# A change to a kernel

A Trainium2 kernel in Tile for eight cores. Each change is traced through the code before it is run; then its result is given, and at the end why.

## The inputs

From the reference program:

~~~python
kernel_name = 'mk_decoder_postln_d1_seqx_r8_68d850'
~~~

The reference program's inputs, by name, type and shape, before any split over the cores:

~~~text
x: bfloat16 [64, 64, 128]
ctx_768: bfloat16 [64, 64, 96]
L0_attn_g1: bfloat16 [128]
L0_attn_Wq: bfloat16 [1024, 128]
L0_attn_Wkv: bfloat16 [128, 128]
L0_attn_Wout: bfloat16 [128, 1024]
L0_attn_g2: bfloat16 [128]
L0_xattn_Wq: bfloat16 [128, 1024]
L0_xattn_Wk: bfloat16 [96, 1024]
L0_xattn_Wv: bfloat16 [96, 1024]
L0_xattn_Wo: bfloat16 [1024, 128]
L0_xattn_bo: bfloat16 [128]
L0_ffn_Wr: bfloat16 [8, 128]
L0_ffn_br: bfloat16 [8]
L0_ffn_Wl1: bfloat16 [8, 128, 512]
L0_ffn_bl1: bfloat16 [8, 512]
L0_ffn_Wl2: bfloat16 [8, 256, 128]
L0_ffn_bl2: bfloat16 [8, 128]
L0_ffn_biases_N: bfloat16 [8]
~~~

## The kernel

This version passes the check below. Parts that the changes do not touch are left out, as marked.

~~~python
import numpy as np
import ml_dtypes
from contextlib import ExitStack
from concourse import mybir, bass
from concourse.kernels.custom_comms.mesh import tile_mesh_allgather_device
BF = mybir.dt.bfloat16
FH = mybir.dt.float16
F32 = mybir.dt.float32
AF = mybir.ActivationFunctionType
OP = mybir.AluOpType
AX = mybir.AxisListType
ET = mybir.EngineType
ALL = ("core_a", "core_b", "hbm")
G = 4
HP = 8
MASK = -30000.0
SC2 = 2.0 ** 20
NBANK = 7
POOL0 = 4.5
ORDER = [(int(w[:-1]), w[-1]) for w in """
    7D 5D 8D 6D 9A 10A 51D 53D 52D 0P 54D 12D 11D 13P 1D 14D 47G 21P 55A 56A 15P 58D 57D 59P 22A 24P 23G 16A 60D 93G 25D 38P 39A 17D
    26D 18P 70P 19A 20A 40P 64P 4G 41D 71D 65A 67P 68A 97P 98D 27P 28D 42A 29A 30A 99P 66D 31D 61P 32D 72G 100A 69D 43A 44D 33P 35D
    62A 63A 34D 45A 36D 101G 102G 103G 113P 84P 85A 104G 73P 114A 94P 95A 86P 87D 88A 46G 74D 75A 76A 37D 96A 179P 180D 89A 48P 49A
    50A 192P 219P 193D 181P 182A 232P 77D 90D 183G 194P 91A 78D 79P 92A 184G 220D 195A 196G 221P 222A 223G 197G 233D 234P 235A 135P
    80D 81D 125P 121P 136A 141P 82D 185D 122A 142A 198D 126A 331P 319P 117P 118A 186D 145P 146A 2P 236G 237G 332D 333P 320D 321P 322A
    115P 199D 116A 224G 3D 83D 187G 200G 225D 238D 239D 143P 226D 188P 240D 369P 370D 323G 324D 334A 127P 201P 189A 144A 357P 202D
    128A 371P 190P 325D 227G 241P 203P 358D 372A 228P 335G 336G 191A 204A 326D 359P 242D 360A 327D 328S 373G 374G 123P 243P 337D 205P
    229D 230P 338D 244A 339D 375D 124A 206D 231A 207D 209A 361G 362G 210A 133P 376D 208D 131P 377D 134A 137P 138A 112G 119P 363D 211D
    245P 364D 365G 212D 329P 330A 340S 246D 213D 214A 247D 129P 106G 139P 120D 249A 215A 248D 216D 341P 250A 251D 378S 252D 342A 153P
    165P 217P 218D 343P 130A 259P 140A 253D 254A 255A 256G 110G 132D 379P 269P 344D 155P 166A 260D 380A 345D 347A 270D 348A 366S 367P
    346D 257P 258D 261P 271P 349D 350D 289P 368A 381P 299P 272A 273G 274G 351D 290D 382D 383D 262A 263G 300D 352A 264G 275D 384D 291P
    353A 276D 175P 385A 386A 387D 277D 278S 292A 293G 161P 388D 176A 265D 389D 266D 294D 301P 302A 267D 303D 159P 295D 154A 390A 304D
    354G 157P 391A 158A 151P 147P 296D 355P 356A 395P 305D 160A 156A 392G 393P 108G 149P 297D 394A 436P 405P 268S 306D 396D 152A 111G
    307D 148A 425P 150A 437D 406D 397P 398A 105G 438P 426D 298S 439A 399D 162A 400G 279P 280D 407P 408A 440D 441G 427P 308S 309P 428A
    281D 282D 283G 401D 402D 409G 457A 442D 284G 429D 430G 310D 311D 173P 177P 169P 312D 285D 167P 178A 163P 286P 313G 164A 443D 171P
    172A 431D 444D 445P 432D 314G 168A 315D 316P 287A 433D 434P 174A 435A 288D 318D 474P 475A 410G 496P 317D 403G 404S 458P 170A 107G
    411D 412D 505P 506A 446D 413D 459D 460D 461D 462D 414S 463D 501P 447P 464D 465A 448D 487P 488A 466D 449D 467D 478P 479A 109G 492P
    493A 450D 451G 502A 452G 483P 470P 471D 472P 473D 415P 416D 468P 497A 417D 418D 480P 484A 419G 453D 494P 495D 481A 476P 498P 469A
    420G 477D 499A 507P 454P 456A 508A 489P 485P 482G 510P 511P 421D 422P 423D 455A 500G 503P 490A 424A 486D 512P 504D 528P 529D 491D
    530D 544P 531D 532D 545A 575P 576A 566P 557P 558A 533D 534D 513P 514P 567A 509D 515P 516P 536D 535A 537D 548P 549A 517P 518P 519D
    521D 520D 571P 522D 572A 540P 523G 541D 542P 562P 543D 553P 554A 546P 550P 524G 525D 555P 526D 547D 551A 527G 563A 568P 569A 538P
    564P 577P 559P 539D 580P 560A 581P 578A 573P 556D 593A 565D 552G 582P 561D 583P 584P 574D 585P 579D 570G 586P 587P 588P 591D 589D
    592D 590D 594A 595A 597D 596D 598G
""".split()]
ACTX = (1, 3, 5, 7)
RPRIO = 200
SPLITS = ((0, 256), (256, 256))
PE, ACT, DVE, POOL, SPQ = "PE", "ACT", "DVE", "POOL", "SPQ"
SPQ0 = 26.0
DMAU = ('s20', 's21', 's30', 's31', 'c00', 'c01', 'c10', 'c11', 'c20', 'c21')
C_ID, C_MQ, C_SE, C_PQ, C_SQ, CW = 0, 128, 192, 704, 960, 1984
def input_shard_spec():
    return {
        "x": (ALL, None, None),
        "ctx_768": (ALL, None, None),
        "L0_xattn_Wq": (None, ALL),
        "L0_xattn_Wk": (None, ALL),
        "L0_xattn_Wv": (None, ALL),
        "L0_xattn_Wo": (ALL, None),
    }
def _consts():
    c = np.zeros((128, CW), np.float32)
    p = np.arange(128)
    h2 = p // 64
    c[:, 0:128] = np.eye(128)
    i64 = p % 64
    c[:, C_MQ:C_MQ + 64] = np.where(np.arange(64)[None, :] > i64[:, None], MASK, 0.0)
    c[:, C_SE:C_SE + 512] = (p % 32)[:, None] == (np.arange(512) // 64)[None, :]
    for t in range(8):
        c[:, C_PQ + 32 * t:C_PQ + 32 * t + 32] = (np.arange(32)[None, :] % 16) == 2 * t + h2[:, None]
        c[:, C_SQ + 128 * t:C_SQ + 128 * t + 128] = SC2 ** 0.5 * ((p[:, None] % 16) == 2 * t + h2[None, :])
    return c.astype(np.float16)
def _consts_bf():
    c = np.zeros((128, 257), np.float32)
    p = np.arange(128)
    c[:, 0:128] = np.eye(128)
    c[:, 128:256] = (p[:, None] // 64) == (p[None, :] // 64)
    c[:, 256] = -1.0 * ((p % 32) >= 16)
    return c.astype(ml_dtypes.bfloat16)
class Bank:
    psum = True
    def __init__(self, name, dt=F32, cls=None):
        self.name, self.dt, self.cls, self.users, self.left, self.t = name, dt, cls, 0, 0, None
    def __getitem__(self, k):
        return self.t[k]
class Lazy:
    psum = False
    def __init__(self, mk, cls):
        self.mk, self.t, self.cls, self.users, self.left = mk, None, cls, 0, 0
    def __getitem__(self, k):
        if self.t is None:
            self.t = self.mk()
        return self.t[k]
class Plan:
    HOP, SAME = 0.2, 0.12
    FILLT = 0.109
    FILL = 0.8
    RES = 0.3
    QUOTA = dict(pm=4, bg=2, pq=3, ffn=5, ex=6, pn=6, pT=6, hs=6, hs2=6, q2s=6, sa=10, ge=10, tb=4)
    def __init__(self):
        self.ops = []
        self.writers = {}
    def load(self, key, t):
        self.writers.setdefault(key, []).append(("t", t))
    def op(self, engs, fn, r=(), w=(), banks=(), prio=None, lat=0.0, ty=(0, 0)):
        if isinstance(engs, tuple):
            engs = [engs]
        deps, t0 = [], 0.0
        for k in r:
            assert k in self.writers, k
            for x in self.writers[k]:
                if isinstance(x, tuple):
                    t0 = max(t0, x[1])
                else:
                    deps.append(x)
        i = len(self.ops)
        for b in banks:
            b.users += 1
        self.ops.append(dict(engs=engs, fn=fn, deps=deps, t0=t0, banks=banks, prio=i if prio is None else prio, lat=lat, ty=ty,
                             name=w[0] if w else ""))
        for k in w:
            self.writers.setdefault(k, []).append(i)
        return i
    def chain(self, eng, steps, r=(), w=(), banks=(), prio=None):
        i = None
        for n, (cost, fn) in enumerate(steps):
            last = n == len(steps) - 1
            key = f"chain{len(self.ops)}"
            i = self.op((eng, cost), lambda e, fn=fn: fn(), r=r, w=w if last else [key], banks=banks, prio=prio)
            r = [key]
        return i
    def replay(self, alloc, warm):
        ops = self.ops
        free = {PE: 0.0, ACT: 0.0, DVE: 0.0, POOL: POOL0, SPQ: SPQ0}
        end, eng_of, last, last_ty = {}, {}, 1.0, 0
        slots = dict.fromkeys(range(NBANK), 0.0)
        assert sorted(i for i, _ in ORDER) == list(range(len(ops)))
        for i, c in ORDER:
            o = ops[i]
            e = {"P": PE, "A": ACT, "D": DVE, "G": POOL, "S": SPQ}[c]
            s = max([free[e], o["t0"]] + [end[d] + ((0.0 if e == PE else self.SAME) if eng_of[d] == e else self.HOP) for d in o["deps"]])
            cost = dict(o["engs"])[e]
            if e == PE:
                if o["ty"][0] != last_ty:
                    cost += self.FILLT
                last_ty = o["ty"][1]
            o["start"], o["eng"], o["cost"] = s, e, cost
            free[e], end[i], eng_of[i] = s + cost, s + cost + o["lat"], e
            if e == PE:
                warm(int((s - last) / (0.32 if s < 3.0 else 0.43) if s < 6.0 else (s - last) * self.FILL / 0.27 if s < 20.0 else max(0.0, s - last - 0.15) / 0.27))
                last = s + cost
            for b in o["banks"]:
                if b.left == b.users and b.psum:
                    b.slot = min((t, k) for k, t in slots.items())[1]
                    del slots[b.slot]
                    b.t = alloc(b)
                b.left -= 1
            o["fn"](e)
            for b in o["banks"]:
                if b.left == 0 and b.psum:
                    slots[b.slot] = end[i]
        return max(end.values())
    def run(self, alloc, warm):
        ops = self.ops
        free = {PE: 0.0, ACT: 0.0, DVE: 0.0, POOL: POOL0, SPQ: SPQ0}
        banks = [0.0] * NBANK
        for o in ops:
            for b in o["banks"]:
                b.left = b.users
        if ORDER:
            return self.replay(alloc, warm)
        end, eng_of = {}, {}
        held = dict.fromkeys(self.QUOTA, 0)
        todo = set(range(len(ops)))
        last_ty = 0
        order = []
        while todo:
            cand = []
            for i in todo:
                o = ops[i]
                if any(d not in end for d in o["deps"]):
                    continue
                new = [b for b in o["banks"] if b.left == b.users]
                np_ = sum(b.psum for b in new)
                if np_ > len(banks) or any(b.cls and held[b.cls] >= self.QUOTA[b.cls] for b in new):
                    continue
                bt = sorted(banks)[np_ - 1] + self.HOP if np_ else 0.0
                opts = []
                for e, c in o["engs"]:
                    if e == PE and o["ty"][0] != last_ty:
                        c = c + self.FILLT
                    s = max([free[e], o["t0"], bt] + [end[d] + ((0.0 if e == PE else self.SAME) if eng_of[d] == e else self.HOP) for d in o["deps"]])
                    opts.append((round(s + (c - o["engs"][0][1]), 2), e, c, s))
                k, e, c, s = min(opts)
                cand.append(((k, o["prio"], i), i, e, c, s, new))
            best = min(cand)[:] if cand else None
            if best is not None:
                _, i, e, c, s, new = best
                for x in sorted(cand, key=lambda x: x[0][1:]):
                    if x[2] == e and x[0][1] < best[0][1] and x[4] < s + self.RES * c:
                        best = x
                        break
            assert best is not None, "out of banks"
            _, i, e, c, s, new = best
            todo.remove(i)
            o = ops[i]
            o["start"], o["eng"], o["cost"] = s, e, c
            if e == PE:
                last_ty = o["ty"][1]
            free[e] = s + c
            end[i] = s + c + o["lat"]
            eng_of[i] = e
            banks.sort()
            for b in new:
                if b.psum:
                    banks.pop(0)
                if b.cls:
                    held[b.cls] += 1
            for b in o["banks"]:
                b.left -= 1
                if b.left == 0:
                    if b.psum:
                        banks.append(end[i])
                    if b.cls:
                        held[b.cls] -= 1
            order.append((i, e, new, s))
        last = 1.0
        for i, e, new, s in order:
            if e == PE:
                warm(int((s - last if s < 20.0 else max(0.0, s - last - 0.5)) * self.FILL / 0.27))
                last = s + dict(ops[i]["engs"])[PE]
            for b in new:
                if b.psum:
                    b.slot, b.t = 0, None
                    b.t = alloc(b)
            ops[i]["fn"](e)
        return max(end.values())
def pe_t(*cols):
    return 0.01 + sum(max(c, 64) for c in cols) / 1930.0
def kernel(tc, ins, outs):
    nc = tc.nc
    out = outs[0]
    groups = [list(range(8))]
    V, S, T, P = nc.vector, nc.scalar, nc.tensor, nc.gpsimd
    ENG = {PE: T, ACT: S, DVE: V, POOL: P}
    with ExitStack() as es:
# ... lines 247 to 251 left out
        wtile = cp.tile([128, 512], BF, name="wtile")
        V.memset(wtile[:], 0.0)
        kbd = cp.tile([128, 8, 2, 64], FH, name="kbd")
        V.memset(kbd[:], 0.0)
        vbd = cp.tile([128, 8, 2, 64], FH, name="vbd")
        V.memset(vbd[:], 0.0)
        wbank = pw_.tile([128, 512], F32, name="wbank")
        def warm(k):
            for _ in range(k):
                T.matmul(wbank[:], lhsT=wtile[:, 0:128], rhs=wtile[:], start=True, stop=True)
        pl = Plan()
        def alloc(b):
            return pb.tile([128, 512 if b.dt == F32 else 1024], b.dt, tag=f"bank{b.slot}", name=b.name)
        def sb_(name, shape, dt):
            return cp.tile(shape, dt, name=name)
# ... lines 267 to 290 left out
        P.dma_start(out=xq[:], in_=ins["L0_xattn_Wq"][:, :])
        xkv = sb_("xkv", [96, 2, 128], BF)
        P.dma_start(out=xkv[:, 0, :], in_=ins["L0_xattn_Wk"][:, :])
        P.dma_start(out=xkv[:, 1, :], in_=ins["L0_xattn_Wv"][:, :])
        xo = sb_("xo", [128, 128], BF)
        P.dma_start(out=xo[:], in_=ins["L0_xattn_Wo"][:, :])
# ... lines 297 to 331 left out
        def tmp(shape, dt, nm="t"):
            uid[0] += 1
            return sb_(f"{nm}{uid[0]}", shape, dt)
        def rot(shape, dt, tag, bufs):
            return Lazy(lambda: wk.tile(shape, dt, tag=tag, name=tag, bufs=bufs), tag if tag in pl.QUOTA else None)
        def copy(e, dst, src):
            if e == ACT:
                S.copy(dst, src)
            else:
                ENG[e].tensor_copy(dst, src)
        def rstd_op(var_fn, n, r, w):
            rs = tmp([128, n], F32, "rs")
            lv = tmp([128, n], F32, "lv")
            s1 = {ACT: lambda: S.activation(lv[:], var_fn(), AF.Ln, bias=epst[:]),
                  POOL: lambda: P.tensor_scalar(lv[:], var_fn(), 1e-5, None, OP.add)}
            s2 = {ACT: lambda: S.activation(rs[:], lv[:], AF.Exp, scale=-0.5),
                  POOL: lambda: P.tensor_tensor(rs[:], lv[:], half[:, 0:n], OP.pow)}
            return rs, lambda e, prio=None: pl.chain(e, [(0.19 if e == ACT else 0.18, s1[e]), (0.1 if e == ACT else 0.35 + 0.16 * n, s2[e])],
                                                     r=r, w=w, prio=prio)
# ... lines 351 to 374 left out
            def f(e):
                for j, g in enumerate(gs):
                    T.transpose(bk[:, 128 * j:128 * j + 128], xn[:, g, :], ident)
# ... lines 378 to 381 left out
        def prep_rows():
            bk, bk1 = Bank("pg"), Bank("pr", BF)
            pl.op((PE, 0.1), lambda e: T.matmul(bk[:, 0:1], lhsT=grow[:], rhs=ones1[:, 0:1], start=True, stop=True), r=["g1", "zero"], w=["pg"], banks=[bk])
            pl.op((DVE, 0.07), lambda e: V.tensor_copy(g1c[:], bk[:, 0:1]), r=["pg"], w=["g1c"], banks=[bk])
            pl.op((PE, 0.1), lambda e: T.transpose(bk1[:, 0:8], rows[:], identb[0:8, 0:8]), r=["rows", "cb"], w=["prows"], banks=[bk1], prio=1300)
            pl.op((DVE, 0.07), lambda e: V.tensor_copy(wrT[:], bk1[:, 0:8]), r=["prows"], w=["wrT"], banks=[bk1], prio=1300)
            pl.op((POOL, 0.1), lambda e: P.tensor_copy(cneg[:], cb[:, 256:257]), r=["cb"], w=["cneg"])
# ... lines 389 to 407 left out
            def f(e):
                for a in range(2):
                    P.tensor_copy(xnD[:, bs, a, :], xnT[:, 256 * hf:256 * hf + 256].rearrange("p (b j) -> p b j", b=4))
            pl.op((POOL, 0.67), f, r=[f"xnT{hf}"], w=[f"xnD{hf}"])
            bk = Bank("pv")
            def f(e):
                for b in range(4):
                    T.matmul(bk[:, 64 * b:64 * b + 64], lhsT=xnD[:, 4 * hf + b].rearrange("p a j -> p (a j)"), rhs=wkvT[:, 2, :], start=True, stop=True)
# ... lines 416 to 426 left out
                def f(e, u=u, bq=bq):
                    for i in range(2):
                        T.matmul(bq[:, 256 * i:256 * i + 256], lhsT=wqT[:, 0, 256 * u + 128 * i:256 * u + 128 * i + 128], rhs=xnT[:, hs], start=True, stop=True)
# ... lines 430 to 441 left out
            def f(e):
                for t in range(HP):
                    for b in range(4):
                        T.matmul(pnq[32 * b:32 * b + 32, 0:64], lhsT=ch[:, C_PQ + 32 * t:C_PQ + 32 * t + 32],
                                 rhs=q2s[t // 2][:, t % 2, 64 * b:64 * b + 64], start=(t == 0), stop=(t == HP - 1), tile_position=(0, 32 * b))
# ... lines 447 to 454 left out
            def f(e):
                for t in range(HP):
                    for b in range(4):
                        r = slice(32 * b, 32 * b + 32)
                        T.matmul(pRs[b][:, 64 * t:64 * t + 64], lhsT=ch[r, C_SQ + 128 * t:C_SQ + 128 * t + 128],
                                 rhs=rq[r, :], start=True, stop=True, tile_position=(32 * b, 0))
            pl.op((PE, pe_t(600)), f, r=[f"rq{hf}", "csq"], w=[f"pRq{hf}"], banks=pRs, ty=(3, 3))
            for b in range(4):
                def f(e, b=b):
                    sl = (slice(None), slice(None), slice(256 * hf + 64 * b, 256 * hf + 64 * b + 64))
                    V.tensor_tensor(qh[sl], q_sb[sl], pRs[b][:].rearrange("p (t i) -> p t i", t=HP), OP.mult)
# ... lines 466 to 470 left out
        AB = sb_("AB", [128, 8, 512], FH)
        bk = Bank("pt", BF)
        def f(e, bk=bk):
            T.transpose(bk[:, 0:128], xq[:], identb)
            T.transpose(bk[:, 128:224], xkv[:, 0, :], identb[0:96, 0:96])
            T.transpose(bk[:, 256:352], xkv[:, 1, :], identb[0:96, 0:96])
        pl.op((PE, pe_t(128, 96, 96)), f, r=["xw", "cb"], w=["pt"], banks=[bk], prio=903)
        def f(e, bk=bk):
            if e == ACT:
                S.activation(xT[:, 0, :], bk[:, 0:128], AF.Copy, scale=0.125)
            else:
                V.tensor_scalar(xT[:, 0, :], bk[:, 0:128], 0.125, None, OP.mult)
            copy(e, xT[:, 1:3, 0:96], bk[:, 128:384].rearrange("p (a c) -> p a c", a=2)[:, :, 0:96])
        pl.op([(ACT, 0.45), (DVE, 0.35)], f, r=["pt"], w=["xT"], banks=[bk], prio=904)
        bks = [Bank("pab0"), Bank("pab1")]
        def f(e, bks=bks):
            for h in range(2):
                r = slice(64 * h, 64 * h + 64)
                T.matmul(bks[h][0:96, 0:128], lhsT=xT[r, 1, 0:96], rhs=xT[r, 0, :], start=True, stop=True)
                T.matmul(bks[h][0:96, 128:256], lhsT=xT[r, 2, 0:96], rhs=xo[r, :], start=True, stop=True)
        pl.op((PE, pe_t(512)), f, r=["xT", "xw"], w=["pab"], banks=bks, prio=905, ty=(4, 4))
        def f(e, bks=bks):
            for h in range(2):
                copy(e, mineAB[0:96, h:4:2, :], bks[h][0:96, 0:256].rearrange("p (a c) -> p a c", a=2))
        pl.op([(ACT, 0.56), (DVE, 0.7)], f, r=["pab", "zero"], w=["mineAB"], banks=bks, prio=906)
        def f(e):
            for i, t in enumerate((wqT[0:1, 0, 0:1], wkvT[0:1, 0, 0:1], wkvT[0:1, 1, 0:1], woT[0:1, 0, 0:1])):
                P.tensor_copy(seen[:, i:i + 1], t)
# ... lines 499 to 503 left out
        def f(e):
            P.memset(w1[:, 0, 0:1], 0.0)
            P.memset(w2[:, 0, 0, 0:1], 0.0)
            P.memset(w1b[:, 0, 0:1], 0.0)
            nc.sync.dma_start(out=w1b[127:128, :, :], in_=zt[:, :].rearrange("a (n h) -> a n h", n=8))
            nc.sync.dma_start(out=w1[0:127, :, :], in_=ins["L0_ffn_Wl1"].rearrange("n d h -> d n h")[0:127])
            nc.sync.dma_start(out=w1[127:128, :, :], in_=ins["L0_ffn_bl1"].rearrange("(a n) h -> a n h", a=1))
            nc.sync.dma_start(out=w1b[0:127, :, :], in_=ins["L0_ffn_Wl1"].rearrange("n d h -> d n h")[127:128].to_broadcast([127, 8, 512]))
            nc.sync.dma_start(out=w2[:], in_=ins["L0_ffn_Wl2"].rearrange("n (c p) d -> p n c d", p=128))
# ... lines 513 to 518 left out
        def f(e, bk=bk):
            for g in range(G):
                T.transpose(bk[0:96, 128 * g:128 * g + 128], ctx[:, g, :], identb)
# ... lines 522 to 546 left out
            def f(e):
                v = lambda a: a.rearrange("p (h j b) -> p h j b", h=8, b=2)
                ENG[e].tensor_tensor(v(pn[:]), v(ex[:]), r8[:].unsqueeze(2).to_broadcast([128, 8, 32, 2]), OP.mult)
# ... lines 550 to 555 left out
            def f(e):
                for t in range(4):
                    T.transpose(bt[:, 128 * t:128 * t + 128], pn[:, 128 * t:128 * t + 128], ident)
# ... lines 559 to 565 left out
            def front(e):
                T.matmul(pm[:], lhsT=ident, rhs=maskq.unsqueeze(1).to_broadcast([128, 8, 64]), start=True, stop=False, skip_group_check=True)
                for t in range(4):
                    for b2 in range(2):
                        T.matmul(pm[64 * b2:64 * b2 + 64, 128 * t:128 * t + 128],
                                 lhsT=qh[:, 4 * k + t, 128 * g + 64 * b2:128 * g + 64 * b2 + 64],
                                 rhs=kbd[:, 2 * g + b2].rearrange("p h j -> p (h j)"), start=False, stop=True, skip_group_check=True)
            pT = softmax(nm, 2 * g + k, pm, [f"qh{g}", f"kbd{g // 2}", "ch"], front, 0.109 + pe_t(768), (0, 1))
            po = Bank("po")
            def f(e):
                for b2 in range(2):
                    T.matmul(po[:].rearrange("p (t i) -> p t i", t=4)[:, :, 64 * b2:64 * b2 + 64],
                             lhsT=vbd[:, 2 * g + b2].rearrange("p h j -> p (h j)"),
                             rhs=pT[:].rearrange("p (t i) -> p t i", t=4)[:, :, 64 * b2:64 * b2 + 64], start=True, stop=True,
                             skip_group_check=True)
# ... lines 581 to 588 left out
        def stats(src):
            st = tmp([128, 6], F32, "st")
            mv = tmp([128, 2], F32, "mv")
            return mv, [(0.2, lambda: V.bn_stats(st[:], src())), (0.08, lambda: V.bn_aggr(mv[:], st[:]))]
# ... lines 593 to 611 left out
            def f(e):
                for t in range(HP):
                    T.matmul(py[:, 0:128], lhsT=oT[g][t // 4][:, 128 * (t % 4):128 * (t % 4) + 128], rhs=woT[:, t, :],
                             start=(t == 0), stop=(t == HP - 1))
# ... lines 616 to 629 left out
        Z = sb_("Z", [128, HP, 8, 2, 64], FH)
        VW = sb_("VW", [128, 8, HP, 128], FH)
        def z_prep(t, prio):
            for h in range(2):
                bz = Bank("pz", cls="bg")
                pl.op((PE, pe_t(512)), lambda e, bz=bz, h=h: T.matmul(bz[:], lhsT=AB[0:96, t, 128 * h:128 * h + 128], rhs=ctxT[:], start=True, stop=True),
                      r=["AB", "ctxT"], w=[f"pz{t}{h}"], banks=[bz], prio=prio)
                pl.op([(ACT, 0.48), (DVE, 0.6)], lambda e, bz=bz, h=h: copy(e, Z[:, t, :, h, :], bz[:].rearrange("p (b j) -> p b j", b=8)),
                      r=[f"pz{t}{h}"], w=[f"Z{t // 4}"], banks=[bz], prio=prio)
        def vw_prep(b, prio):
            for k in range(2):
                bz = Bank("pvw", cls="bg")
                def f(e, k=k, bz=bz):
                    for h in range(2):
                        T.matmul(bz[64 * h:64 * h + 64, :], lhsT=ctxT[:, 64 * b:64 * b + 64],
                                 rhs=AB[0:96, 4 * k:4 * k + 4, 256 + 128 * h:384 + 128 * h], start=True, stop=True)
                pl.op((PE, pe_t(512)), f, r=["AB", "ctxT"], w=[f"pvw{b}{k}"], banks=[bz], prio=prio, ty=(1, 1))
                pl.op([(ACT, 0.48), (DVE, 0.6)], lambda e, bz=bz, k=k: copy(e, VW[:, b, 4 * k:4 * k + 4, :], bz[:].rearrange("p (t o) -> p t o", t=4)),
                      r=[f"pvw{b}{k}"], w=[f"VW{b // 2}"], banks=[bz], prio=prio)
        pN = [[None, None] for _ in range(G)]
        def cross_unit(g, k):
            nm = f"c{g}{k}"
            pm = Bank("pm", cls="pm")
            def front(e):
                for b2 in range(2):
                    T.matmul(pm[64 * b2:64 * b2 + 64, :], lhsT=x1T[g][:, 64 * b2:64 * b2 + 64],
                             rhs=Z[:, 4 * k:4 * k + 4, 2 * g + b2].rearrange("p t h j -> p t (h j)"), start=True, stop=True)
            pN[g][k] = softmax(nm, 8 + 2 * g + k, pm, [f"x1T{g}", f"Z{k}"], front, pe_t(512), (1, 1))
        def cross_out(g):
            py = Bank("py")
            def f(e):
                T.matmul(py[:, 0:128], lhsT=ones1[:], rhs=bor[:, 0:128], start=True, stop=False, skip_group_check=True)
                for t in range(HP):
                    for b2 in range(2):
                        T.matmul(py[64 * b2:64 * b2 + 64, 0:128],
                                 lhsT=pN[g][t // 4][:, 128 * (t % 4) + 64 * b2:128 * (t % 4) + 64 * b2 + 64],
                                 rhs=VW[:, 2 * g + b2, t, :], start=False, stop=(t == HP - 1), skip_group_check=True)
# ... lines 667 to 676 left out
        def self_group(g):
            for k in range(2):
                self_unit(g, k)
            self_out(g)
        def cross_group(g):
            for k in range(2):
                cross_unit(g, k)
            cross_out(g)
# ... lines 685 to 695 left out
            def f(e, bs=bs, gs=gs):
                T.matmul(bs[:, 0:8 * len(gs)], lhsT=ones1[:], rhs=bor[:, 128:136].unsqueeze(1).to_broadcast([1, len(gs), 8]), start=True, stop=False, skip_group_check=True)
                for j, g in enumerate(gs):
                    T.matmul(bs[:, 8 * j:8 * j + 8], lhsT=x2Ta[:, 128 * g:128 * g + 128], rhs=wrT[:], start=False, stop=True, skip_group_check=True)
# ... lines 700 to 718 left out
            def f(e, be=be, ew=ew, m=m):
                for j in range(m):
                    T.transpose(be[0:8, 128 * j:128 * j + 128], ew[:, j, :], ident)
# ... lines 722 to 728 left out
                def f(e, bE=bE, x0=x0, per=per, ew=ew, m=m, n=n):
                    for i in range(per):
                        for j in range(m):
                            T.transpose(bE[:, n * i + 128 * j:n * i + 128 * j + 128], ew[:, j, x0 + i:x0 + i + 1].to_broadcast([128, 128]), ident)
# ... lines 733 to 741 left out
                def f(e, x=x, ba=ba, lo=lo, n=n):
                    for c in range(2):
                        T.matmul(ba[:, n * c:n * c + n], lhsT=w1a[:, x, 128 * c:128 * c + 128], rhs=x2To[:, lo:lo + n], start=True, stop=True, skip_group_check=True)
# ... lines 745 to 747 left out
                def f(e, x=x, bb=bb, lo=lo, n=n, x2w=x2wA):
                    for c in range(2):
                        T.matmul(bb[:, n * c:n * c + n], lhsT=w1a[:, x, 256 + 128 * c:384 + 128 * c], rhs=x2w[:, x, lo:lo + n], start=True, stop=True, skip_group_check=True)
# ... lines 751 to 763 left out
            def f(e, py=py, m=m, lo=lo, n=n, ewT=ewT):
                for j in range(m):
                    T.matmul(py[:, 128 * j:128 * j + 128], lhsT=ewT[:, j:n:m], rhs=bl2[:], start=(j == 0), stop=False, skip_group_check=True)
                for j in range(m):
                    T.matmul(py[:, 128 * j:128 * j + 128], lhsT=x2Ta[:, lo + j:lo + n:m], rhs=ident, start=False, stop=False, skip_group_check=True)
# ... lines 769 to 771 left out
                def f(e, py=py, x=x, m=m, n=n, ge=gts[x]):
                    for j in range(m):
                        for c in range(2):
                            T.matmul(py[:, 128 * j:128 * j + 128], lhsT=ge[:, c, j:n:m], rhs=w2[:, x, c, :], start=False,
                                     stop=(x == 7 and c == 1), skip_group_check=True)
# ... lines 777 to 796 left out
            def f(e, si=si, ev=ev, mine=mine, lo=lo, n=n, m=m):
                if si == 0 and DMAU:
                    for g in range(G):
                        P.tensor_copy(seen[:, 4 + g:5 + g], x2[g][0:1, 0:1])
                tile_mesh_allgather_device(tc, ev[:], mine[:].rearrange("p g f -> p (g f)"), "R p f -> S p R f", replica_groups=groups)
                of = out.rearrange("b s d -> (b s) d").rearrange("(r k) d -> r k d", r=8)[:, lo:lo + n, :].rearrange("r (p m) d -> p r m d", m=m)
                nc.sync.dma_start(out=of, in_=ev[:].rearrange("p r (m d) -> p r m d", m=m))
# ... lines 804 to 808 left out
~~~

## The check

Each version is built for the chip and then run in the instruction-level simulator with its race detector on. The run must end, and the outputs must be finite and agree with the reference within bounds. A version can fail by a data race, a semaphore race, a deadlock, NaN or inf, wrong values, a read of memory that it has not written, or a refusal by the build. The simulator fills memory that was never written with NaN and refuses most reads of bytes that still belong to an earlier tile. Tile gives a tile its slot at its first write; tiles of one tag take their slots in the order in which the code first writes them, while other ready work may be reordered; a deadlock over slots is found when the kernel is built.

## Change 1, to the kernel above

~~~diff
--- before.py
+++ after.py
@@ -17,31 +17,7 @@
 SC2 = 2.0 ** 20
 NBANK = 7
 POOL0 = 4.5
-ORDER = [(int(w[:-1]), w[-1]) for w in """
-    7D 5D 8D 6D 9A 10A 51D 53D 52D 0P 54D 12D 11D 13P 1D 14D 47G 21P 55A 56A 15P 58D 57D 59P 22A 24P 23G 16A 60D 93G 25D 38P 39A 17D
-    26D 18P 70P 19A 20A 40P 64P 4G 41D 71D 65A 67P 68A 97P 98D 27P 28D 42A 29A 30A 99P 66D 31D 61P 32D 72G 100A 69D 43A 44D 33P 35D
-    62A 63A 34D 45A 36D 101G 102G 103G 113P 84P 85A 104G 73P 114A 94P 95A 86P 87D 88A 46G 74D 75A 76A 37D 96A 179P 180D 89A 48P 49A
-    50A 192P 219P 193D 181P 182A 232P 77D 90D 183G 194P 91A 78D 79P 92A 184G 220D 195A 196G 221P 222A 223G 197G 233D 234P 235A 135P
-    80D 81D 125P 121P 136A 141P 82D 185D 122A 142A 198D 126A 331P 319P 117P 118A 186D 145P 146A 2P 236G 237G 332D 333P 320D 321P 322A
-    115P 199D 116A 224G 3D 83D 187G 200G 225D 238D 239D 143P 226D 188P 240D 369P 370D 323G 324D 334A 127P 201P 189A 144A 357P 202D
-    128A 371P 190P 325D 227G 241P 203P 358D 372A 228P 335G 336G 191A 204A 326D 359P 242D 360A 327D 328S 373G 374G 123P 243P 337D 205P
-    229D 230P 338D 244A 339D 375D 124A 206D 231A 207D 209A 361G 362G 210A 133P 376D 208D 131P 377D 134A 137P 138A 112G 119P 363D 211D
-    245P 364D 365G 212D 329P 330A 340S 246D 213D 214A 247D 129P 106G 139P 120D 249A 215A 248D 216D 341P 250A 251D 378S 252D 342A 153P
-    165P 217P 218D 343P 130A 259P 140A 253D 254A 255A 256G 110G 132D 379P 269P 344D 155P 166A 260D 380A 345D 347A 270D 348A 366S 367P
-    346D 257P 258D 261P 271P 349D 350D 289P 368A 381P 299P 272A 273G 274G 351D 290D 382D 383D 262A 263G 300D 352A 264G 275D 384D 291P
-    353A 276D 175P 385A 386A 387D 277D 278S 292A 293G 161P 388D 176A 265D 389D 266D 294D 301P 302A 267D 303D 159P 295D 154A 390A 304D
-    354G 157P 391A 158A 151P 147P 296D 355P 356A 395P 305D 160A 156A 392G 393P 108G 149P 297D 394A 436P 405P 268S 306D 396D 152A 111G
-    307D 148A 425P 150A 437D 406D 397P 398A 105G 438P 426D 298S 439A 399D 162A 400G 279P 280D 407P 408A 440D 441G 427P 308S 309P 428A
-    281D 282D 283G 401D 402D 409G 457A 442D 284G 429D 430G 310D 311D 173P 177P 169P 312D 285D 167P 178A 163P 286P 313G 164A 443D 171P
-    172A 431D 444D 445P 432D 314G 168A 315D 316P 287A 433D 434P 174A 435A 288D 318D 474P 475A 410G 496P 317D 403G 404S 458P 170A 107G
-    411D 412D 505P 506A 446D 413D 459D 460D 461D 462D 414S 463D 501P 447P 464D 465A 448D 487P 488A 466D 449D 467D 478P 479A 109G 492P
-    493A 450D 451G 502A 452G 483P 470P 471D 472P 473D 415P 416D 468P 497A 417D 418D 480P 484A 419G 453D 494P 495D 481A 476P 498P 469A
-    420G 477D 499A 507P 454P 456A 508A 489P 485P 482G 510P 511P 421D 422P 423D 455A 500G 503P 490A 424A 486D 512P 504D 528P 529D 491D
-    530D 544P 531D 532D 545A 575P 576A 566P 557P 558A 533D 534D 513P 514P 567A 509D 515P 516P 536D 535A 537D 548P 549A 517P 518P 519D
-    521D 520D 571P 522D 572A 540P 523G 541D 542P 562P 543D 553P 554A 546P 550P 524G 525D 555P 526D 547D 551A 527G 563A 568P 569A 538P
-    564P 577P 559P 539D 580P 560A 581P 578A 573P 556D 593A 565D 552G 582P 561D 583P 584P 574D 585P 579D 570G 586P 587P 588P 591D 589D
-    592D 590D 594A 595A 597D 596D 598G
-""".split()]
+ORDER = []
 ACTX = (1, 3, 5, 7)
 RPRIO = 200
 SPLITS = ((0, 256), (256, 256))
~~~

### Trace

1. The diff has one hunk. It replaces the 599-entry `ORDER` list with `ORDER = []`. No tile, shape or instruction body is edited. What it can touch: the branch `if ORDER: return self.replay(alloc, warm)`, the emission order of all ops, the engine chosen for each op with several options, the count of `warm` matmuls, and the PSUM tag in `tag=f"bank{b.slot}"`.

2. Which path runs? `run` sets `b.left = b.users` for every bank, then tests `ORDER`. An empty list is false, so `replay` and its assertion `sorted(i for i, _ in ORDER) == list(range(len(ops)))` are never reached. The greedy loop runs instead. Its names (`held`, `todo`, `order`, `banks`) are all defined in `run`. `free` holds all five engines, SPQ included, so an op whose only option is SPQ finds its key. This closes without a name error.

3. Does the greedy loop keep data dependencies? An op becomes a candidate only if every `d` in `o["deps"]` is in `end`. `end[i]` is set when the op is chosen, and the op is appended to `order` at the same moment. First trip: only ops with empty `deps` qualify, the t0-loaded ones among them. Middle trip, `pab`: it waits for the `xT` copy, which waits for `pt`. Last trip: the ops that write the output come after the FFN ops through their keys. The emitted list is therefore a topological order of the same graph `replay` was given. `load` entries add only a time; their DMAs are issued before the run.

4. Is a read possibly emitted before its write, giving NaN? Keys with several writers, such as `Z0` with four t values and two halves, collect all writers in `self.writers`, and a reader takes those registered when its op is created. That list does not depend on `ORDER`. In the printed bodies the read tiles carry keys: `AB` and `ctxT` for `z_prep`, `x1T` and `Z` for `cross_unit`. Semaphores are generated by Tile from the emitted accesses, so two engines sharing a tile stay ordered in either emission.

5. Does an engine choice become illegal? Options come from the op's own `engs`. The PSUM copies offer ACT and DVE, for example `[(ACT, 0.48), (DVE, 0.6)]`; the printed POOL ops use SBUF tiles (`xnD` from `xnT`, `cneg` from `cb`). The Trainium skill's PSUM page bars GpSimd from PSUM, and no printed option pairs the two. In `rstd_op` the dictionaries hold ACT and POOL, and its caller supplies the engine.

6. Do the warm matmuls misbehave? `warm(int(...))` may receive zero; `range` then yields nothing. They write only `wbank` from the zeroed `wtile` with `start=True`. A different count alters time, not values.

7. Now the PSUM slots. In `replay` a bank took the slot with the smallest free time, so the tags were bank0 to bank6. The greedy path does `b.slot, b.t = 0, None` and then `alloc(b)`: every bank now has tag `bank0`. How many slots has that tag? The pool `pb` is created in the left-out lines 247 to 251. With seven tags beside `wbank`, the passing build needs one slot per tag: 7 + 1 = 8 banks of 2 KiB, the full PSUM. A fixed count of one would leave `bank0` a single slot here; a count that depends on `ORDER` could give seven. The printed lines do not decide it.

8. What would one slot do? The `py` of the FFN is first written by the `bl2` matmul and is read out only after x = 7, whose `ge` tiles come from `ba` and `bb`. If `py` is first written before some `ba` on the same tag, `ba` waits for the release of `py` and `py` waits for `ba`: a cycle found at build.

9. What would seven slots do? The greedy loop starts with `banks = [0.0] * NBANK`, pops one per new PSUM bank, and appends one when `left` reaches 0. An op with `np_ > len(banks)` is not a candidate. So at most 7 banks are live at any point of the emitted list: `pRs` takes four at once, `pab` two. A tile first written in that order finds a slot once the ops ahead of it finish, and those need nothing later. No cycle arises. The greedy path is coherent only with such a one-tag, `NBANK`-slot pool, as the literal slot 0 beside a count of 7 indicates.

10. Can the greedy loop itself stall at `assert best is not None, "out of banks"`? The `pm` quota is 4, `bg` 2, `pq` 3 and `ffn` 5, while unclassed banks such as `py` and `po` are bounded only by 7. Classed SBUF tiles are held the same way. A stall needs every op whose deps are met to lack free banks (`np_ > len(banks)`) or quota for its class. Short chains (`pz` matmul then copy) release by themselves, and the FFN quota of 5 leaves two. No printed chain forces a stall, though softmax and the `self_unit` tail are partly left out.

11. Do the exchanges stay consistent across cores? The order is computed in Python from constants alone, so all eight cores emit the same sequence of gathers. The key dependencies hold each gather behind its producer.

12. Weighing: dependencies, engine legality and the live bank count hold under the greedy path. The riskiest new access is the first write of each bank on tag `bank0`; the count that closes it is `banks = [0.0] * NBANK` with `np_ > len(banks)`, provided the pool has matching slots in this mode. Without them a slot deadlock at build comes first. The path is written as a complete alternative, so a pass is forecast with a sizeable reservation for the deadlock.

Verdict before the run: it passes the check (chance of passing: 60 in 100).

### Result

The version deadlocked.

~~~text
concourse.bass_interp.DeadlockException: Deadlock detected!
Tile pv_410 (needed by I-411, InstMatmult from kernel.py::391) is waiting for a slot of tag 'bank0' of pool 'pbig' (bufs=1); all of that tag's slots are held by pk_407.
If the tiles on a line above must be live at the same time, raise bufs= for their tag or give some of them another tag.
Core 0, ins I-412, InstMatmult from kernel.py::391 deadlocked waiting for instruction I-411, InstMatmult from kernel.py::391 to start in instruction I-412
Core 0, ins I-413, InstMatmult from kernel.py::391 deadlocked waiting for instruction I-411, InstMatmult from kernel.py::391 to start in instruction I-413
Core 0, ins I-418, InstMatmult from kernel.py::405 deadlocked waiting for instruction I-414, InstMatmult from kernel.py::391 to start in instruction I-418
Core 0, ins I-418, InstMatmult from kernel.py::405 deadlocked waiting for instruction I-411, InstMatmult from kernel.py::391 to start in instruction I-418
Core 0, ins I-419, InstMatmult from kernel.py::405 deadlocked waiting for instruction I-418, InstMatmult from kernel.py::405 to start in instruction I-419
Core 0, ins I-419, InstMatmult from kernel.py::405 deadlocked waiting for instruction I-411, InstMatmult from kernels/tile_own_8
~~~

## Trying a fix

Tile `pv_410` needs a slot of `bank0`, pool `pbig` has `bufs=1` for it, and `pk_407` holds it. By its body and the 24 removed lines, line 391 is the `pv` matmul in the loop over four `b`; line 405 is the later `bq` matmul, I-418. The message is cut after that. `ORDER = []` sends `run` down the greedy path, which counts `NBANK` = 7 free banks but then sets `b.slot, b.t = 0, None` for each, so tiles counted as live together share one slot. Step 7 left the slot count open. A user of `pk_407` likely comes after I-411 in the emitted list. A repair must give each counted bank its own tag; a larger `bufs` would multiply `replay`'s seven tags. Carrying the number with the free time mends every bank, `pRs` and `py` included.

~~~diff
--- before.py
+++ after.py
@@ -140,5 +140,5 @@
         ops = self.ops
         free = {PE: 0.0, ACT: 0.0, DVE: 0.0, POOL: POOL0, SPQ: SPQ0}
-        banks = [0.0] * NBANK
+        banks = [(0.0, k) for k in range(NBANK)]
         for o in ops:
             for b in o["banks"]:
@@ -161,5 +161,5 @@
                 if np_ > len(banks) or any(b.cls and held[b.cls] >= self.QUOTA[b.cls] for b in new):
                     continue
-                bt = sorted(banks)[np_ - 1] + self.HOP if np_ else 0.0
+                bt = sorted(banks)[np_ - 1][0] + self.HOP if np_ else 0.0
                 opts = []
                 for e, c in o["engs"]:
@@ -190,5 +190,5 @@
             for b in new:
                 if b.psum:
-                    banks.pop(0)
+                    b.slot = banks.pop(0)[1]
                 if b.cls:
                     held[b.cls] += 1
@@ -197,5 +197,5 @@
                 if b.left == 0:
                     if b.psum:
-                        banks.append(end[i])
+                        banks.append((end[i], b.slot))
                     if b.cls:
                         held[b.cls] -= 1
@@ -208,5 +208,5 @@
             for b in new:
                 if b.psum:
-                    b.slot, b.t = 0, None
+                    b.t = None
                     b.t = alloc(b)
             ops[i]["fn"](e)
~~~

A number returns to `banks` only when the last user of its tile is placed, so every release comes ahead of the next first write on that tag. The tags stay bank0 to bank6, the same seven slots as in `replay`. The greedy choice uses the same times and had already finished without "out of banks". Open are the `bufs` of the `rot` tags against `QUOTA`, and gathers or overwrites in left-out lines that the new order could expose. Chance of passing: 76 in 100.

The patched version passed the check.

The run confirms that the greedy order completes once each counted bank keeps its own number; the patched version was not run on a chip. The patch cures the fault and keeps `ORDER = []`, giving up nothing of the change. The place of the outstanding user of `pk_407` stays a guess at left-out lines. "24 removed lines" is wrong: 25 are removed and one added, a shift of 24. "A repair must give each counted bank its own tag" is too strict: while `ORDER` is empty only the tag `bank0` is used, so seven slots for that one tag would fill the same seven banks, though no run tried it. No run tested the hunks alone.

## Why change 1 failed

The deciding rule is from the code and the message: tiles of one tag share `bufs` slots, and once all of them are held a new tile waits until one is released. Before the change, `replay` kept live banks apart with `b.slot = min((t, k) for k, t in slots.items())[1]` followed by `del slots[b.slot]`, so tiles live together never shared a tag.

On a chip. The build stops while the instructions are being ordered, so no program exists and nothing reaches a chip.

The trace in hindsight. Step 7 found the collapse onto `bank0` and worked out that the passing build has one slot per tag, seven tags plus `wbank` filling eight banks. It then left open a pool count that depends on `ORDER`, which nothing printed suggests. Step 9 took the next leap: "The greedy path is coherent only with such a one-tag, `NBANK`-slot pool, as the literal slot 0 beside a count of 7 indicates." Coherence of a fallback path was assumed from its being there. The patched version shows that seven tags of one slot each serve that path as well.

The change edits only the list, so the count of one inferred for the passing build was the one to carry over. With it, a deadlock was the likelier forecast. Step 8 named the failure under one slot, with another pair than the message's. Step 12 repeated the assumption and put a pass first.

To carry over. When a change switches a kernel to a fallback scheduler, compare the tags that path gives its tiles with the `bufs` the passing path implies; seven modelled banks under one tag with one slot deadlock as soon as two must be live together.
